# AdaLN transformer block with power-of-two-lag attention and block-quantised feed-forward layer

A Trainium2 kernel in raw Bass, and a series of changes to it. Each change is traced through the code, then its result is given.

The kernel runs `B` batches of 512 tokens by 256 channels through a software pipeline over `STEPS`, in which each engine works on different batches in one step. For each lag in `OFFS` the vector engine multiplies a shifted slice of `vT` by softmax weights that the tensor engine has broadcast into PSUM; product 0 goes to `pv_buf[:, BB]` and the others to four ring slots of `pv_buf`. The scalar engine starts `pv_buf[:, A]`, Pool adds the ring slots into `A` or `BB` and merges the halves, and in the last batch the vector engine shares these adds. The tensor engine then projects `A` (in the last batch, which has no merge, `A` and `BB`) with the gated output weights, and the residual, second norm, quantisation and feed-forward stages follow. All order between engines and DMAs comes from hand-placed counting semaphores such as `s_pv`, `s_add` and `s_acc0`.

## The inputs

The reference program's inputs, by name, type and shape:

~~~text
L0_attn_x: float32 [8, 512, 256]
L0_attn_Wq: float32 [256, 256]
L0_attn_bq: float32 [256]
L0_attn_Wk: float32 [256, 256]
L0_attn_bk: float32 [256]
L0_attn_Wv: float32 [256, 256]
L0_attn_bv: float32 [256]
L0_attn_Wo: float32 [256, 256]
L0_attn_bo: float32 [256]
L0_ffn_weight: float32 [256, 256]
L0_ffn_bias: float32 [256]
L0_c: float32 [8, 256]
L0_wmod: float32 [256, 1536]
~~~

## The kernel

This version passes the check below. Parts that the changes do not touch are left out, as marked.

~~~python
from contextlib import ExitStack
import concourse.bass as bass
from concourse import mybir
ALU = mybir.AluOpType
ACT = mybir.ActivationFunctionType
F32 = mybir.dt.float32
F32R = mybir.dt.float32r
BF16 = mybir.dt.bfloat16
F8 = mybir.dt.float8e4
AX_X = mybir.AxisListType.X
P = 128
HEADS = 16
LN_EPS = 1e-5
BLOCK = 32
FP6_MAX = 7.5
MX_EPS = 1e-30
TO_E4M3 = 64.0
TIE_DOWN = -(2.0 ** -21) / TO_E4M3
def adaln_block(nc, x, wq, bq, wk, bk, wv, bv, wo, bo, wf, bf, cond, wmod, out):
    B, L, D = x.shape
    NT = L // P
    NC = D // P
    DH = D // HEADS
    HC = HEADS // NC
    INV_SCALE = 1.0 / float(DH) ** 0.5
    NB = D // BLOCK
    MODS = wmod.shape[1] // D
    assert P % DH == 0 and L == 512 and D == 256
    OFFS = [0]
    while 2 * max(OFFS[-1], 1) < L or OFFS[-1] == 0:
        OFFS.append(max(1, 2 * OFFS[-1]))
    NO = len(OFFS)
    assert NO == 10
    SLOT = [2 * (n % 4) + n // 4 for n in range(8)] + [8, 10]
    NS = 11
    REST = NS
    SLOTS = NS + 1
    SCOL = 192
    CHUNKS = SLOTS // 4
    ORDER = [0, 1, 2, REST] + list(range(3, NO))
    NORD = len(ORDER)
    REST_AT = ORDER.index(REST)
    SETS = [[0, 1, 2, 3], [4, 5, 6, 7], [8, 9]]
    A, BB, RING = 0, 1, 2
    NRING = 4
    MERGE = NO
    ADDS = [1, 2, 3, 4, 5, 6, MERGE, 7, 8, 9]
    INTO_A = [2, 4, 6, 7, 8, 9, MERGE]
    NADD = len(ADDS)
    LAST_POOL = [2, 3, 4, 5]
    LAST_DVE = [1, 6, 7, 8, 9]
    GA, GB, CB, SB = range(4)
    NROWS = 4
    NSPLIT = 3
    NX1 = 3
    rows_dram = nc.dram_tensor("mod_rows", [B, NROWS, D], F32, kind="Internal")
    cols_dram = nc.dram_tensor("mod_cols", [B, P, 2 * NC], F32, kind="Internal")
    bias_dram = nc.dram_tensor("gated_biases", [B, NSPLIT, 2, D], BF16, kind="Internal")
    bq_dram = nc.dram_tensor("q_bias_rows", [1, NSPLIT, D], BF16, kind="Internal")
    with ExitStack() as ctx:
        def sb(name, shape, dt=F32):
            return ctx.enter_context(nc.sbuf_tensor(name, shape, dt))
        def sem(name):
            return ctx.enter_context(nc.semaphore(name))
        ps01, ps23, ps45, ps67 = (ctx.enter_context(nc.psum_tensor(f"ps{i}", [P, 2, 512], F32)) for i in range(4))
        ident = sb("ident", [P, P])
        sel_sum = sb("sel_sum", [P, 2, NC, 32])
        sel_bc = sb("sel_bc", [P, 4, NC, P], F32R)
        tie = sb("tie", [P, 1])
        minus_half = sb("minus_half", [P, NT])
        ones3 = sb("ones3", [NSPLIT, L], BF16)
        w_raw = sb("w_raw", [P, 5, NC, D])
        wT = sb("wT", [P, 5, NC, D])
        bias_rows = sb("bias_rows", [2 * NC, P])
        bias_cols = sb("bias_cols", [P, 2 * NC])
        bq_split = sb("bq_split", [1, NSPLIT, D], BF16)
        bias_q = sb("bias_q", [NSPLIT, D], BF16)
        wf_amax = sb("wf_amax", [P, NC * NB])
        wf_scale = sb("wf_scale", [P, NC * NB])
        wf_inv = sb("wf_inv", [P, NC * NB])
        wf_q = sb("wf_q", [P, NC * D], F8)
        siluT = sb("siluT", [P, NC, B])
        pv_buf = sb("pv_buf", [P, RING + NRING, NC, L])
        wmod_sb = pv_buf[:, 0:3, :, :].rearrange("p a c l -> p (a c l)").rearrange("p (k n) -> p k n", k=NC)
        mod = pv_buf[0:B, 3:5, :, :].rearrange("p a c l -> p (a c l)")[:, 0:MODS * D].rearrange("b (m n) -> b m n", n=D)
        split8 = sb("split8", [B, NSPLIT, 2, D], BF16)
        bias_att = sb("bias_att", [NSPLIT, D], BF16)
        bias_ffn = sb("bias_ffn", [NSPLIT, D], BF16)
        rows8 = sb("rows8", [B, NROWS, D])
        cols8 = sb("cols8", [P, B, 2 * NC])
        row_ga = sb("row_ga", [P, 1, D])
# ... lines 92 to 107 left out
        mean2, diff2 = (sb(nm, [P, NT]) for nm in ("mean2", "diff2"))
        prod = sb("prod", [P, NO, NC, L])
        s_sb = sb("s_sb", [P, L])
        s2_sb = sb("s2_sb", [64, L])
# ... lines 112 to 126 left out
        x1_norm = sb("x1_norm", [P, NT, D])
        h2 = sb("h2", [P, NT, D])
        amax = sb("amax", [P, NT * NB])
        mx_scale = sb("mx_scale", [P, NT * NB])
        mx_inv = sb("mx_inv", [P, NT * NB])
        zq = sb("zq", [P, NT * D])
        q8 = sb("q8", [P, NT * D], F8)
        xd = zq[:, :].rearrange("p (t c) -> p t c", c=D)
        xdT = sb("xdT", [P, NC, L])
        outb = sb("outb", [P, NT, D])
        cond_sb, cond_e, cond_r, silu = (h2[0:B, i, :] for i in range(NT))
        brow = zq[0:B, 0:2 * D].rearrange("b (i c) -> b i c", c=D)
        bq_row, bq_rest = (zq[0:1, i * D:i * D + D] for i in (2, 3))
        sgn, mag = outb[0:B, 0:2, :], outb[0:B, 2:4, :]
        gated8, rest8 = (xdT[0:B, i, :].rearrange("b (i c) -> b i c", c=D) for i in range(2))
        s_cond = sem("condition_loaded")
        s_small = sem("small_loaded")
        s_bqrow = sem("q_bias_loaded")
        s_bqs = sem("q_bias_split")
        s_bqout = sem("q_bias_spilled")
        s_bq = sem("q_bias_rows_loaded")
        s_brow = sem("bias_rows_loaded")
        s_w_in = [sem(f"{nm}_loaded") for nm in ("wq", "wk", "wv", "wo", "wf")]
        s_wmod = [sem(f"wmod_{nm}_loaded") for nm in ("columns", "rows")]
        s_spill = sem("modulation_spilled")
        s_const = sem("constants_made")
        s_cset = sem("setup_dve_step")
        s_aset = sem("setup_act_step")
        s_pset = sem("setup_pe_step")
        s_selbc = sem("sel_bc_made")
        s_wTe = sem("weights_transposed")
# ... lines 158 to 185 left out
        s_T = sem("scores_by_token")
        s_sm = sem("softmax_dve_step")
        s_max = sem("max_ready")
        s_em = sem("exp_of_max_ready")
        s_d = sem("scores_less_max")
        s_e = sem("exps_ready")
        s_w = sem("weights_normalised")
        s_hi = sem("weights_high_part")
        s_lo = sem("weights_split")
        s_wrp = sem("weight_rows_in_psum")
        s_wr = sem("weight_rows_ready")
        s_bc = sem("weights_broadcast")
        s_acc0 = sem("acc_started")
        s_pv = sem("pv_product_done")
        s_add = sem("pv_pool_added")
        s_addl = sem("pv_last_dve_added")
        s_wog = sem("wo_gated")
        s_wfg = sem("wf_gated")
        s_yp = sem("y_in_psum")
        s_x1 = sem("x1_ready")
        s_post = sem("post_dve_step")
        s_x1n = sem("x1_norm_ready")
        s_mod = sem("x1_norm_scaled")
        s_h2 = sem("h2_ready")
        s_z = sem("zq_ready")
        s_q8 = sem("q8_ready")
        s_xd = sem("xd_ready")
        s_xdTp = sem("xdT_in_psum")
        s_xdT = sem("xdT_ready")
        s_ffp = sem("ffn_in_psum")
        s_outb = sem("out_ready")
        CONST_SUM = 6 + 4 * NC
        CONST_BC = CONST_SUM + 3
        CONST_ALL = CONST_BC + NO - 1
        SETUP_COLS, SETUP_MOD, SETUP_ROWS, SETUP_WF = 6, 7, 14, 20
        NBQ, NGATED = 5, 5
        NLN1, NRS1, NLN2, NLN2D, NRS2 = 3, 2, 3, 3, 2
        NPOST = 3
        NSM = 5
        TILE = [(t // 2, (t % 2) * D) for t in range(NT)]
        LAST = B - 1
        STEPS = range(-3, B + 3)
        def has(i):
            return 0 <= i < B
        def upto(i):
            return min(max(i, 0), B)
        def by_token(ps):
            return ps[:, :, :].rearrange("p k (t c) -> p (k t) c", c=D)
        def over(small, n):
            return small.unsqueeze(2).broadcast_to([small.shape[0], small.shape[1], n])
        def ring(n):
            return pv_buf[:, RING + (n - 1) % NRING]
        def adds_before(b, n):
            return NADD * b + ADDS.index(n) + 1
        def last_adds(n):
            return NADD * LAST + LAST_POOL.index(n) + 1
        def modulate(engine, ops, b):
            engine.wait_ge(s_rowm, 16 * b + 16)
            engine.wait_ge(s_x1n, b + 1)
            ops.tensor_tensor(x1_norm[:, :, :], x1_norm[:, :, :], rows_mod[:, 0:1, :].broadcast_to([P, NT, D]),
                              ALU.mult).then_inc(s_mod, 1)
            engine.wait_ge(s_mod, b + 1)
            if b > 0:
                engine.wait_ge(s_z, b)
            ops.tensor_tensor(h2[:, :, :], x1_norm[:, :, :], rows_mod[:, 1:2, :].broadcast_to([P, NT, D]),
                              ALU.add).then_inc(s_h2, 1)
        block = ctx.enter_context(nc.Block())
        @block.sync
        def _(sp):
            def tokens(ap):
                return ap.rearrange("(t p) c -> p t c", p=P)
            sp.dma_start(cond_sb[:, :], cond).then_inc(s_cond, 16)
            sp.dma_start(bq_row[:, :], bq.rearrange("(o c) -> o c", o=1)).then_inc(s_bqrow, 16)
            for i, bias in enumerate((bk, bv)):
                sp.dma_start(bias_rows[NC * i:NC * i + NC, :], bias.rearrange("(c p) -> c p", p=P)).then_inc(s_small, 16)
            wmod_v = wmod.rearrange("(k p) n -> p k n", p=P)
            n_cols = 2 * D
            sp.dma_start(wmod_sb[:, :, 0:n_cols], wmod_v[:, :, 0:n_cols]).then_inc(s_wmod[0], 16)
            sp.dma_start(x_in[:, :, :], tokens(x[0])).then_inc(s_xin, 16)
            def weight(i):
                v = (wq, wk, wv, wo, wf)[i]
                sp.dma_start(w_raw[:, i, :, :], v.rearrange("(c p) k -> p c k", p=P)).then_inc(s_w_in[i], 16)
            for i in (1, 0, 2):
                weight(i)
            sp.dma_start(wmod_sb[:, :, n_cols:], wmod_v[:, :, n_cols:]).then_inc(s_wmod[1], 16)
            sp.wait_ge(s_bqs, NBQ)
            sp.dma_start(bq_dram.ap(), bq_split[:, :, :]).then_inc(s_bqout, 16)
# ... lines 273 to 279 left out
            def load_x(b):
                sp.wait_ge(s_xnorm, b)
                sp.dma_start(x_in[:, :, :], tokens(x[b])).then_inc(s_xin, 16)
            def load_cols(b):
                sp.wait_ge(s_hT, b)
                sp.dma_start(cols[:, :], cols_dram.ap()[b]).then_inc(s_cols, 16)
            def load_rows_mod(b):
                if b > 0:
                    sp.wait_ge(s_h2, b)
                sp.dma_start(rows_mod[:, :, :], rows_dram.ap()[b, CB:SB + 1].partition_broadcast(P)).then_inc(s_rowm, 16)
            def load_row_gb(b):
                if b > 0:
                    sp.wait_ge(s_wfg, b)
                sp.dma_start(row_gb[:, :, :], rows_dram.ap()[b, GB:GB + 1].partition_broadcast(P)).then_inc(s_rowgb, 16)
            def load_row_ga(b):
                if b > 0:
                    sp.wait_ge(s_wog, b)
                sp.dma_start(row_ga[:, :, :], rows_dram.ap()[b, GA:GA + 1].partition_broadcast(P)).then_inc(s_rowga, 16)
            def load_bias_att(b):
                if b > 0:
                    sp.wait_ge(s_yp, b)
                sp.dma_start(bias_att[:, :], bias_dram.ap()[b, :, 0]).then_inc(s_batt, 16)
            def load_bias_ffn(b):
                if b > 0:
                    sp.wait_ge(s_ffp, 2 * b)
                sp.dma_start(bias_ffn[:, :], bias_dram.ap()[b, :, 1]).then_inc(s_bffn, 16)
            def load_x_res(b):
                sp.wait_ge(s_x1, b)
                sp.dma_start(x_res[:, :, :], tokens(x[b])).then_inc(s_xres, 16)
            def store(b):
                sp.wait_ge(s_outb, 2 * b + 2)
                sp.dma_start(tokens(out[b]), outb[:, :, :]).then_inc(s_out, 16)
# ... lines 312 to 350 left out
            sp.wait_ge(s_out, 16 * B)
        @block.gpsimd
        def _(pool):
            nc.gpsimd.memset(ident[:, :], 0.0).then_inc(s_const, 1)
            pool.wait_ge(s_const, 1)
            nc.gpsimd.affine_select(out=ident[:, :], in_=ident[:, :], compare_op=ALU.not_equal, fill=1.0, base=0,
                                    pattern=[[-1, P]], channel_multiplier=1).then_inc(s_const, 1)
            nc.gpsimd.memset(tie[:, :], TIE_DOWN).then_inc(s_const, 1)
            nc.gpsimd.memset(minus_half[:, :], -0.5).then_inc(s_const, 1)
            nc.gpsimd.memset(sel_sum[:, :, :, :], 1.0).then_inc(s_const, 1)
            nc.gpsimd.memset(ones3[:, :], 1.0).then_inc(s_const, 1)
            pool.wait_ge(s_const, 6)
            n = 6
            for half_ in range(2):
                for c in range(NC):
                    base = 16 * half_ + HC * c
                    v = sel_sum[:, half_, c, :]
                    nc.gpsimd.affine_select(out=v, in_=v, compare_op=ALU.is_ge, fill=0.0, base=DH * base,
                                            pattern=[[-DH, 32]], channel_multiplier=1).then_inc(s_const, 1)
                    n += 1
                    pool.wait_ge(s_const, n)
                    nc.gpsimd.affine_select(out=v, in_=v, compare_op=ALU.is_ge, fill=0.0, base=DH - 1 - DH * base,
                                            pattern=[[DH, 32]], channel_multiplier=-1).then_inc(s_const, 1)
                    n += 1
            assert n == CONST_SUM
            nc.gpsimd.memset(sel_bc_f[:, :, :, :], 0.0).then_inc(s_const, 1)
            for part in range(2):
                pool.wait_ge(s_const, CONST_SUM + 1 + part)
                v = sel_bc_f[:, :, :, :].rearrange("p s c (g k) -> p s (c g) k", k=DH)
                nc.gpsimd.affine_select(out=v, in_=v, compare_op=ALU.not_equal, fill=1.0, base=-16 * part,
                                        pattern=[[-32, 4], [-1, HEADS], [0, DH]],
                                        channel_multiplier=1).then_inc(s_const, 1)
            for n in range(1, NO):
                nc.gpsimd.memset(prod[:, n, :, 0:OFFS[n]], 0.0).then_inc(s_const, 1)
            def split_gated_biases():
                pool.wait_ge(s_cset, SETUP_ROWS)
                nc.gpsimd.tensor_copy(split8[:, 0], gated8[:, :, :]).then_inc(s_split, 1)
                pool.wait_ge(s_split, 1)
                nc.gpsimd.tensor_tensor(rest8[:, :, :], gated8[:, :, :], split8[:, 0], ALU.subtract).then_inc(s_split, 1)
                pool.wait_ge(s_split, 2)
                nc.gpsimd.tensor_copy(split8[:, 1], rest8[:, :, :]).then_inc(s_split, 1)
                pool.wait_ge(s_split, 3)
                nc.gpsimd.tensor_tensor(rest8[:, :, :], rest8[:, :, :], split8[:, 1], ALU.subtract).then_inc(s_split, 1)
                pool.wait_ge(s_split, 4)
                nc.gpsimd.tensor_copy(split8[:, 2], rest8[:, :, :]).then_inc(s_split, 1)
            def gate_projection(b):
                pool.wait_ge(s_rowga, 16 * b + 16)
                if b == 0:
                    pool.wait_ge(s_wTe, 4)
                else:
                    pool.wait_ge(s_yp, b)
                nc.gpsimd.tensor_tensor(wo_g[:, :, :], wT[:, 3, :, :],
                                        row_ga[:, :, :].broadcast_to([P, NC, D]), ALU.mult).then_inc(s_wog, 1)
            def gate_ffn(b):
                pool.wait_ge(s_rowgb, 16 * b + 16)
                if b == 0:
                    pool.wait_ge(s_wTe, 5)
                else:
                    pool.wait_ge(s_ffp, 2 * b)
                nc.gpsimd.tensor_tensor(wf_g[:, :, :], wT[:, 4, :, :],
                                        row_gb[:, :, :].broadcast_to([P, NC, D]), ALU.mult).then_inc(s_wfg, 1)
            def rstd_before(b):
                pool.wait_ge(s_var1, b + 1)
                if b > 0:
                    pool.wait_ge(s_xnorm, b)
                nc.gpsimd.tensor_tensor(rstd1[:, :], var1[:, :], minus_half[:, :], ALU.pow).then_inc(s_rs1, 1)
                pool.wait_ge(s_rs1, NRS1 * b + 1)
                nc.gpsimd.tensor_tensor(shift1[:, :], negmean1[:, :], rstd1[:, :], ALU.mult).then_inc(s_rs1, 1)
            def rstd_after(b):
                pool.wait_ge(s_var2, b + 1)
                nc.gpsimd.tensor_tensor(rstd2[:, :], var2[:, :], minus_half[:, :], ALU.pow).then_inc(s_rs2, 1)
                pool.wait_ge(s_rs2, NRS2 * b + 1)
                nc.gpsimd.tensor_tensor(shift2[:, :], negmean2[:, :], rstd2[:, :], ALU.mult).then_inc(s_rs2, 1)
            def add(b, n):
                i = ADDS.index(n)
                to_a = n in INTO_A
                o = 0 if n == MERGE else OFFS[n]
                if n != MERGE:
                    pool.wait_ge(s_pv, NO * b + n + 1)
                if to_a:
                    pool.wait_ge(s_acc0, b + 1)
                if i:
                    pool.wait_ge(s_add, NADD * b + i)
                dst = pv_buf[:, A if to_a else BB, :, o:L]
                src = pv_buf[:, BB] if n == MERGE else ring(n)
                nc.gpsimd.tensor_tensor(dst, dst, src[:, :, o:L], ALU.add).then_inc(s_add, 1)
            def add_last(n):
                pool.wait_ge(s_pv, NO * LAST + n + 1)
                if n == LAST_POOL[0]:
                    pool.wait_ge(s_acc0, LAST + 1)
                else:
                    pool.wait_ge(s_add, last_adds(n) - 1)
                o = OFFS[n]
                dst = pv_buf[:, A, :, o:L]
                nc.gpsimd.tensor_tensor(dst, dst, ring(n)[:, :, o:L], ALU.add).then_inc(s_add, 1)
            for b in STEPS:
                if b == 0:
                    split_gated_biases()
                if has(b - 2) and b - 2 != LAST:
                    modulate(pool, nc.gpsimd, b - 2)
                if has(b - 3):
                    gate_ffn(b - 3)
                if has(b):
                    gate_projection(b)
                if has(b + 3):
                    rstd_before(b + 3)
                if has(b) and b != LAST:
                    for n in ADDS[0:3]:
                        add(b, n)
                    if has(b - 1):
                        rstd_after(b - 1)
                    for n in ADDS[3:]:
                        add(b, n)
                if b == LAST:
                    rstd_after(b - 1)
                    for n in LAST_POOL:
                        add_last(n)
                if b - 1 == LAST:
                    rstd_after(LAST)
        @block.tensor
        def _(pe):
            pe.wait_ge(s_const, 3)
            pe.wait_ge(s_cset, 3)
            for k in range(NC):
                mm = nc.tensor.transpose(ps23[:, 0, B * k:B * k + B], silu[:, P * k:P * k + P], ident[0:B, 0:B])
            mm.then_inc(s_pset, 1)
            def modulation(dst, j):
                for k in range(NC):
                    mm = nc.tensor.matmul(dst, siluT[:, k, :], wmod_sb[:, k, 512 * j:512 * j + 512],
                                          start=(k == 0), stop=(k == NC - 1))
                return mm
            pe.wait_ge(s_aset, 2)
            pe.wait_ge(s_wmod[0], 16)
            modulation(ps45[0:B, 0, :], 0).then_inc(s_pset, 1)
            pe.wait_ge(s_cset, 5)
            for j in range(2 * NC):
                mm = nc.tensor.transpose(ps23[:, 1, B * j:B * j + B], mod[:, j // NC, P * (j % NC):P * (j % NC) + P],
                                         ident[0:B, 0:B])
            pe.wait_ge(s_small, 32)
            mm = nc.tensor.transpose(ps23[:, 1, 64:64 + 2 * NC], bias_rows[:, :], ident[0:2 * NC, 0:2 * NC])
            mm.then_inc(s_pset, 1)
            def weight_transposes(i):
                if i < 4:
                    pe.wait_ge(s_w_in[i], 16)
                if i == 3:
                    pe.wait_ge(s_wTe, 3)
                if i == 4:
                    pe.wait_ge(s_cset, SETUP_WF)
                    pe.wait_ge(s_pv, NO)
                ps = (ps01, ps67, ps45, ps45, ps45)[i]
                for k in range(NC):
                    for c in range(NC):
                        mm = nc.tensor.transpose(ps[:, k, P * c:P * c + P], w_raw[:, i, c, P * k:P * k + P],
                                                 ident[:, :])
                mm.then_inc(s_pset, 1)
            def other_modulation():
                pe.wait_ge(s_wmod[1], 16)
                pe.wait_ge(s_wTe, 2)
                modulation(ps67[0:B, 0, :], 1)
                modulation(ps67[0:B, 1, :], 2).then_inc(s_pset, 1)
            for i in range(3):
                weight_transposes(i)
            def h_transposes(b):
                pe.wait_ge(s_xnorm, b + 1)
                if b == 0:
                    pe.wait_ge(s_cset, SETUP_COLS)
                else:
                    pe.wait_ge(s_v, 2 * b)
                for t in range(NT):
                    for c in range(NC):
                        mm = nc.tensor.transpose(ps23[:, c, P * t:P * t + P], x_norm[:, t, P * c:P * c + P],
                                                 ident[:, :])
                mm.then_inc(s_hTp, 1)
            def k_rows(b, j):
                if j == 0:
                    pe.wait_ge(s_hT, b + 1)
                    if b == 0:
                        pe.wait_ge(s_wTe, 3)
                for k in range(NC):
                    mm = nc.tensor.matmul(ps23[:, j, :], wT[:, 1, k, P * j:P * j + P], hT[:, k, :],
                                          start=(k == 0), stop=(k == NC - 1))
                mm.then_inc(s_kp, 1)
            def q_rows(b):
                if b == 0:
                    pe.wait_ge(s_bq, 16)
                    pe.wait_ge(s_const, 6)
                else:
                    pe.wait_ge(s_prod, NO * b)
                for j in range(NC):
                    nc.tensor.matmul(ps01[:, j, :], bias_q[:, P * j:P * j + P], ones3[:, :], start=True, stop=False)
                    for k in range(NC):
                        mm = nc.tensor.matmul(ps01[:, j, :], wT[:, 0, k, P * j:P * j + P], hT[:, k, :],
                                              start=False, stop=(k == NC - 1))
                mm.then_inc(s_q, 1)
            def v_rows(b, j):
                if b == 0:
                    pe.wait_ge(s_k, NC)
                else:
                    pe.wait_ge(s_wr, CHUNKS * (b - 1) + (3, 2)[j])
                for k in range(NC):
                    mm = nc.tensor.matmul(ps23[:, j, :], wT[:, 2, k, P * j:P * j + P], hT[:, k, :],
                                          start=(k == 0), stop=(k == NC - 1))
                mm.then_inc(s_vp, 1)
            def head_sums(b, which):
                pe.wait_ge(s_prod, NO * b + max(SETS[which]) + 1)
                if which == 0:
                    pe.wait_ge(s_k, NC * upto(b + 2))
# ... lines 558 to 570 left out
            def scores_by_token(b):
                pe.wait_ge(s_s, 2 * b + 2)
                if b == 0:
                    pe.wait_ge(s_cset, SETUP_MOD)
                else:
                    pe.wait_ge(s_pv, NO * (b - 1) + NO - 1)
                for t in range(NT):
                    col = SCOL * (t % 2)
                    nc.tensor.transpose(ps67[:, t // 2, col:col + P], s_sb[:, P * t:P * t + P], ident[:, :])
                    mm = nc.tensor.transpose(ps67[:, t // 2, col + P:col + SCOL], s2_sb[:, P * t:P * t + P],
                                             ident[0:64, 0:64])
                mm.then_inc(s_T, 1)
# ... lines 583 to 596 left out
            def broadcast(b, k):
                s = REST if ORDER[k] == REST else SLOT[ORDER[k]]
                ps = (ps45, ps67)[k % 2]
                if k == 0:
# ... lines 601 to 603 left out
                    else:
                        pe.wait_ge(s_pv, NO * b)
                    if b == 1:
                        pe.wait_ge(s_wTe, 5)
# ... lines 608 to 611 left out
                if k >= 2:
                    if ORDER[k - 2] == REST:
                        pe.wait_ge(s_acc0, b + 1)
                    else:
                        pe.wait_ge(s_pv, NO * b + ORDER[k - 2] + 1)
                pe.wait_ge(s_wr, CHUNKS * b + s // 4 + 1)
                for c in range(NC):
# ... lines 619 to 621 left out
            def project(b):
# ... lines 623 to 625 left out
                else:
                    pe.wait_ge(s_pv, NO * b + NO - 1)
                for k2 in range(2):
                    nc.tensor.matmul(ps67[:, k2, :].rearrange("p (t c) -> p t c", c=D), ones3[:, 0:P],
                                     bias_att[:, :].unsqueeze(1).broadcast_to([NSPLIT, 2, D]), start=True, stop=False)
                pe.wait_ge(s_wog, b + 1)
                def add_up(part, last):
                    for t in range(NT):
                        k2, col = TILE[t]
                        for k in range(NC):
                            mm = nc.tensor.matmul(ps67[:, k2, col:col + D], pv_buf[:, part, k, P * t:P * t + P],
                                                  wo_g[:, k, :], start=False,
                                                  stop=last and t % 2 == 1 and k == NC - 1)
                    return mm
                if b == LAST:
                    pe.wait_ge(s_add, last_adds(LAST_POOL[-1]))
                    add_up(A, False)
                    pe.wait_ge(s_addl, len(LAST_DVE))
                    mm = add_up(BB, True)
                else:
                    pe.wait_ge(s_add, NADD * (b + 1))
                    mm = add_up(A, True)
                mm.then_inc(s_yp, 1)
            def xd_transposes(b):
                pe.wait_ge(s_xd, b + 1)
                pe.wait_ge(s_pv, NO * upto(b + 3))
                for t in range(NT):
                    for c in range(NC):
                        mm = nc.tensor.transpose(ps45[:, c, P * t:P * t + P], xd[:, t, P * c:P * c + P], ident[:, :])
                mm.then_inc(s_xdTp, 1)
            def ffn(b, half_):
                if half_ == 0:
# ... lines 658 to 661 left out
                    if b > 0:
                        pe.wait_ge(s_outb, 2 * b)
                else:
                    pe.wait_ge(s_outb, 2 * b + 1)
                nc.tensor.matmul(ps23[:, 0, :].rearrange("p (t c) -> p t c", c=D), ones3[:, 0:P],
# ... lines 667 to 721 left out
                    ffn(b - 3, 0)
                if pre:
                    head_sums(b + 1, 1)
                if main:
                    broadcast(b, 9)
                if post:
                    ffn(b - 3, 1)
                if pre:
                    head_sums(b + 1, 2)
                if main:
                    broadcast(b, 10)
                if pre:
                    scores_by_token(b + 1)
        @block.scalar
        def _(act):
            act.wait_ge(s_cond, 16)
            nc.scalar.activation(cond_e[:, :], cond_sb[:, :], ACT.Exp, scale=-1.0).then_inc(s_aset, 1)
            act.wait_ge(s_pset, 1)
            nc.scalar.activation(siluT[:, :, :], ps23[:, 0, 0:NC * B].rearrange("p (k b) -> p k b", b=B),
                                 ACT.Copy).then_inc(s_aset, 1)
            def evacuate_weight(i):
                act.wait_ge(s_pset, 4 + i + (i >= 3))
                ps = (ps01, ps67, ps45, ps45, ps45)[i]
                nc.scalar.activation(wT[:, i, :, :], ps[:, :, 0:D], ACT.Copy).then_inc(s_wTe, 1)
            def norm(src, dst, rstd, shift, done):
                for t in range(NT):
                    ins = nc.scalar.activation(dst[:, t, :], src[:, t, :], ACT.Identity,
                                               scale=rstd[:, t:t + 1], bias=shift[:, t:t + 1])
                ins.then_inc(done, 1)
            def sums_before(b):
                act.wait_ge(s_xin, 16 * b + 16)
                for t in range(NT):
                    ins = nc.scalar.activation(dump[:, t, :], x_in[:, t, :], ACT.Identity, accum_out=sum1[:, t:t + 1])
                ins.then_inc(s_ln1, 1)
# ... lines 756 to 767 left out
            def norm_before(b):
                act.wait_ge(s_rs1, NRS1 * (b + 1))
                if b > 0:
                    act.wait_ge(s_hTp, b)
                norm(x_in, x_norm, rstd1, shift1, s_xnorm)
            def sums_after(b):
                act.wait_ge(s_x1, b + 1)
                for t in range(NT):
                    ins = nc.scalar.activation(dump[:, t, :], x1[:, b % NX1, t, :], ACT.Identity,
                                               accum_out=sum2[:, t:t + 1])
                ins.then_inc(s_ln2, 1)
# ... lines 779 to 790 left out
            def norm_after(b):
                act.wait_ge(s_rs2, NRS2 * (b + 1))
                if b > 0:
                    act.wait_ge(s_h2, b)
                norm(x1[:, b % NX1], x1_norm, rstd2, shift2, s_x1n)
            def h_modulated(b):
                act.wait_ge(s_hTp, b + 1)
                if b == 0:
                    act.wait_ge(s_cset, SETUP_COLS)
                    mod_cols = cols8[:, 0, :]
                else:
                    act.wait_ge(s_cols, 16 * b)
                    mod_cols = cols
                for c in range(NC):
                    ins = nc.scalar.activation(hT[:, c, :], ps23[:, c, :], ACT.Identity,
                                               scale=mod_cols[:, NC + c:NC + c + 1], bias=mod_cols[:, c:c + 1])
                ins.then_inc(s_hT, 1)
            def evacuate_k(b, j):
                act.wait_ge(s_kp, NC * b + j + 1)
                if b > 1:
                    act.wait_ge(s_prod, NO * (b - 1))
                nc.scalar.activation(kT[:, b % 2, j, :], ps23[:, j, :], ACT.Identity,
                                     bias=bias_cols[:, j:j + 1]).then_inc(s_k, 1)
            def evacuate_v(b):
                if b > 1:
                    act.wait_ge(s_pv, NO * (b - 1))
                    act.wait_ge(s_acc0, b - 1)
                for i, c in enumerate((1, 0)):
                    act.wait_ge(s_vp, NC * b + i + 1)
                    nc.scalar.activation(vT[:, b % 2, c, :], ps23[:, c, :], ACT.Identity,
                                         bias=bias_cols[:, NC + c:NC + c + 1],
                                         accum_out=v_sum[:, b % 2, c:c + 1]).then_inc(s_v, 1)
            def evacuate_xd(b):
                act.wait_ge(s_xdTp, b + 1)
                if b > 0:
                    act.wait_ge(s_ffp, 2 * b)
                for c in range(NC):
                    ins = nc.scalar.activation(xdT[:, c, :], ps45[:, c, :], ACT.Copy)
                ins.then_inc(s_xdT, 1)
            def start_acc(b):
                act.wait_ge(s_bc, NORD * b + REST_AT + 1)
                act.wait_ge(s_v, 2 * b + 2)
                if b > 0:
                    act.wait_ge(s_yp, b)
                for c in range(NC):
                    ins = nc.scalar.activation(pv_buf[:, A, c, :], ps67[:, c, :], ACT.Copy,
                                               scale=v_sum[:, b % 2, c:c + 1])
                ins.then_inc(s_acc0, 1)
            for b in STEPS:
                main, pre, ahead, norm1 = has(b), has(b + 1), has(b + 2), has(b + 3)
# ... lines 841 to 906 left out
        def _(dve):
            def chain(s, per, b):
                k = [0]
                def link(ins):
                    k[0] += 1
                    ins.then_inc(s, 1)
                    dve.wait_ge(s, per * b + k[0])
                return link, k
# ... lines 915 to 969 left out
            def last_variance():
# ... lines 971 to 981 left out
                link(nc.vector.scalar_tensor_tensor(out=diff2[:, :], in0=diff2[:, :], scalar=0.25, in1=diff2[:, :],
                                                    op0=ALU.mult, op1=ALU.mult))
                nc.vector.tensor_tensor(var2[:, :], var2[:, :], diff2[:, :], ALU.add).then_inc(s_var2, 1)
                assert k[0] == NLN2D
            def qk_product(b, n):
                if n == 0:
                    dve.wait_ge(s_q, b + 1)
                    dve.wait_ge(s_k, NC * (b + 1))
                    if b > 0:
                        dve.wait_ge(s_sp, 2 * b)
                o = OFFS[n]
                nc.vector.tensor_tensor(prod[:, n, :, o:L], ps01[:, :, o:L], kT[:, b % 2, :, 0:L - o],
                                        ALU.mult).then_inc(s_prod, 1)
            def residual(b):
                dve.wait_ge(s_yp, b + 1)
                dve.wait_ge(s_xres, 16 * b + 16)
                nc.vector.tensor_tensor(x1[:, b % NX1], by_token(ps67), x_res[:, :, :], ALU.add).then_inc(s_x1, 1)
            def block_maxima(b):
                link, k = chain(s_post, NPOST, b)
                dve.wait_ge(s_h2, b + 1)
                link(nc.vector.tensor_reduce(amax[:, :], h2[:, :, :].rearrange("p t (g k) -> p (t g) k", k=BLOCK), AX_X,
                                             ALU.max, apply_absolute_value=True))
                link(nc.vector.tensor_scalar(mx_scale[:, :], amax[:, :], TO_E4M3 / FP6_MAX, TO_E4M3 * MX_EPS,
                                             ALU.mult, ALU.max))
                nc.vector.reciprocal(mx_inv[:, :], mx_scale[:, :]).then_inc(s_post, 1)
                assert k[0] == NPOST - 1
            def quantise(b):
                dve.wait_ge(s_post, NPOST * b + NPOST)
                if b > 0:
                    dve.wait_ge(s_xdTp, b)
                nc.vector.tensor_tensor(zq[:, :].rearrange("p (g k) -> p g k", k=BLOCK),
                                        h2[:, :, :].rearrange("p t (g k) -> p (t g) k", k=BLOCK),
                                        over(mx_inv[:, :], BLOCK), ALU.mult).then_inc(s_z, 1)
            def dequantise(b):
                dve.wait_ge(s_q8, b + 1)
                nc.vector.tensor_tensor(xd[:, :, :].rearrange("p t (g k) -> p (t g) k", k=BLOCK),
                                        q8[:, :].rearrange("p (g k) -> p g k", k=BLOCK),
                                        over(mx_scale[:, :], BLOCK), ALU.mult).then_inc(s_xd, 1)
            def result(b, half_):
                dve.wait_ge(s_ffp, 2 * b + half_ + 1)
                if b > 0 and half_ == 0:
                    dve.wait_ge(s_out, 16 * b)
                t = slice(2 * half_, 2 * half_ + 2)
                nc.vector.tensor_tensor(outb[:, t, :], ps23[:, 0, :].rearrange("p (t c) -> p t c", c=D),
                                        x1[:, b % NX1, t, :], ALU.add).then_inc(s_outb, 1)
            def scores_view(k2, order):
                v = ps67[:, k2, 0:2 * SCOL].rearrange("p (t s h) -> p t s h", t=2, h=HEADS)[:, :, 0:NS, :]
                return v.rearrange(f"p t s h -> {order}")
            def softmax_max(b):
                link, k = chain(s_sm, NSM, b)
# ... lines 1032 to 1043 left out
            def per_head(v, n):
                return v[:, :, :].unsqueeze(2).broadcast_to([P, NT, n, HEADS])
            def softmax_weights(b):
                link, k = chain(s_sm, NSM, b)
# ... lines 1048 to 1051 left out
                link(nc.vector.tensor_reduce(z_sum[:, :, :], w[:, :, 0:NS, :].rearrange("p t s h -> p t h s"), AX_X,
                                             ALU.add))
                link(nc.vector.scalar_tensor_tensor(out=z_all[:, :, :], in0=em[:, :, :], scalar=float(L),
                                                    in1=z_sum[:, :, :], op0=ALU.mult, op1=ALU.add))
                link(nc.vector.reciprocal(z_inv[:, :, :], z_all[:, :, :]))
                nc.vector.tensor_tensor(w[:, :, REST, :], em[:, :, :], z_inv[:, :, :], ALU.mult)
# ... lines 1058 to 1060 left out
            def softmax_low(b):
                dve.wait_ge(s_hi, b + 1)
                nc.vector.tensor_tensor(w_split[:, :, :, 1, :], w[:, :, :, :],
                                        w_split[:, :, :, 0, :].bitcast(F32), ALU.subtract).then_inc(s_lo, 1)
            def pv_product(b, n):
                o = OFFS[n]
                k = ORDER.index(n)
                ps = (ps45, ps67)[k % 2]
                dve.wait_ge(s_bc, NORD * b + k + 1)
                if n == 0:
                    dve.wait_ge(s_v, 2 * b + 2)
                    if b > 0:
                        dve.wait_ge(s_add, adds_before(b - 1, MERGE))
                    dst = pv_buf[:, BB]
                else:
                    if n == 1 and b > 0:
                        dve.wait_ge(s_add, NADD * b)
                    if n > NRING:
                        if b == LAST:
                            if n - NRING in LAST_DVE:
                                dve.wait_ge(s_addl, LAST_DVE.index(n - NRING) + 1)
                            else:
                                dve.wait_ge(s_add, last_adds(n - NRING))
                        else:
                            dve.wait_ge(s_add, adds_before(b, n - NRING))
                    dst = ring(n)
                nc.vector.tensor_tensor(dst[:, :, o:L], ps[:, :, o:L], vT[:, b % 2, :, 0:L - o],
                                        ALU.mult).then_inc(s_pv, 1)
            def add_last(n):
                o = OFFS[n]
                i = LAST_DVE.index(n)
                dve.wait_ge(s_pv, NO * LAST + n + 1)
                if i:
                    dve.wait_ge(s_addl, i)
                dst = pv_buf[:, BB, :, o:L]
                nc.vector.tensor_tensor(dst, dst, ring(n)[:, :, o:L], ALU.add).then_inc(s_addl, 1)
            for b in STEPS:
                main, pre = has(b), has(b + 1)
                def qk(*ns):
                    if pre:
                        for n in ns:
                            qk_product(b + 1, n)
                def pv(n):
                    if main:
                        pv_product(b, n)
                        if b == LAST and n - 1 in LAST_DVE:
                            add_last(n - 1)
# ... lines 1108 to 1157 left out
_INS = ["L0_attn_x", "L0_attn_Wq", "L0_attn_bq", "L0_attn_Wk", "L0_attn_bk", "L0_attn_Wv", "L0_attn_bv", "L0_attn_Wo",
        "L0_attn_bo", "L0_ffn_weight", "L0_ffn_bias", "L0_c", "L0_wmod"]
def kernel(**inputs):
# ... lines 1161 to 1165 left out
    for name in _INS:
        a = np.ascontiguousarray(inputs[name])
        arrays[f"in_{name}"] = a
        args.append(nc.dram_tensor(f"in_{name}", a.shape, mybir.dt.from_np(a.dtype), kind="ExternalInput").ap())
    out = nc.dram_tensor("out_x", arrays["in_L0_attn_x"].shape, F32, kind="ExternalOutput").ap()
    adaln_block(nc, *args, out)
    r = run_bass_kernel_spmd(nc, [arrays], core_ids=[0])
    return r.results[0]["out_x"]
~~~

## The check

Each version is built for the chip and then run in the instruction-level simulator with its race detector on. The run must end, and the outputs must be finite and agree with the reference within bounds. A version can fail by a data race (a PSUM bank conflict among them), a semaphore race, a deadlock, NaN or inf, wrong values, a read of memory that it has not written, or a refusal by the build. The simulator fills memory that was never written with NaN and refuses most reads of bytes that still belong to an earlier tile.

## Change 1, to the kernel above

~~~diff
--- before.py
+++ after.py
@@ -44,8 +44,9 @@
     A, BB, RING = 0, 1, 2
     NRING = 4
     MERGE = NO
-    ADDS = [1, 2, 3, 4, 5, 6, MERGE, 7, 8, 9]
-    INTO_A = [2, 4, 6, 7, 8, 9, MERGE]
+    ADDS = [1, 3, 5, 6, MERGE, 7, 8, 9]
+    DMA_ADDS = [2, 4]
+    INTO_A = [2, 5, 6, 7, 8, 9, MERGE]
     NADD = len(ADDS)
     LAST_POOL = [2, 3, 4, 5]
     LAST_DVE = [1, 6, 7, 8, 9]
@@ -198,6 +199,7 @@
         s_acc0 = sem("acc_started")
         s_pv = sem("pv_product_done")
         s_add = sem("pv_pool_added")
+        s_addd = sem("pv_dma_added")
         s_addl = sem("pv_last_dve_added")
         s_wog = sem("wo_gated")
         s_wfg = sem("wf_gated")
@@ -237,6 +239,8 @@
             return pv_buf[:, RING + (n - 1) % NRING]
         def adds_before(b, n):
             return NADD * b + ADDS.index(n) + 1
+        def dma_adds(b, n):
+            return 16 * (len(DMA_ADDS) * b + DMA_ADDS.index(n) + 1)
         def last_adds(n):
             return NADD * LAST + LAST_POOL.index(n) + 1
         def modulate(engine, ops, b):
@@ -427,13 +431,24 @@
                 o = 0 if n == MERGE else OFFS[n]
                 if n != MERGE:
                     pool.wait_ge(s_pv, NO * b + n + 1)
-                if to_a:
-                    pool.wait_ge(s_acc0, b + 1)
+                if n == 5:
+                    pool.wait_ge(s_addd, dma_adds(b, 2))
+                if n == MERGE:
+                    pool.wait_ge(s_addd, dma_adds(b, 4))
                 if i:
                     pool.wait_ge(s_add, NADD * b + i)
                 dst = pv_buf[:, A if to_a else BB, :, o:L]
                 src = pv_buf[:, BB] if n == MERGE else ring(n)
                 nc.gpsimd.tensor_tensor(dst, dst, src[:, :, o:L], ALU.add).then_inc(s_add, 1)
+            def dma_add(b, n):
+                pool.wait_ge(s_pv, NO * b + n + 1)
+                if n == 2:
+                    pool.wait_ge(s_acc0, b + 1)
+                else:
+                    pool.wait_ge(s_add, adds_before(b, 3))
+                o = OFFS[n]
+                nc.gpsimd.dma_start(pv_buf[:, A if n in INTO_A else BB, :, o:L], ring(n)[:, :, o:L],
+                                    accum_op=ALU.add).then_inc(s_addd, 16)
             def add_last(n):
                 pool.wait_ge(s_pv, NO * LAST + n + 1)
                 if n == LAST_POOL[0]:
@@ -455,11 +470,13 @@
                 if has(b + 3):
                     rstd_before(b + 3)
                 if has(b) and b != LAST:
-                    for n in ADDS[0:3]:
-                        add(b, n)
+                    add(b, 1)
+                    dma_add(b, 2)
+                    add(b, 3)
+                    dma_add(b, 4)
                     if has(b - 1):
                         rstd_after(b - 1)
-                    for n in ADDS[3:]:
+                    for n in ADDS[2:]:
                         add(b, n)
                 if b == LAST:
                     rstd_after(b - 1)
@@ -1081,6 +1098,8 @@
                                 dve.wait_ge(s_addl, LAST_DVE.index(n - NRING) + 1)
                             else:
                                 dve.wait_ge(s_add, last_adds(n - NRING))
+                        elif n - NRING in DMA_ADDS:
+                            dve.wait_ge(s_addd, dma_adds(b, n - NRING))
                         else:
                             dve.wait_ge(s_add, adds_before(b, n - NRING))
                     dst = ring(n)
~~~

The change takes products 2 and 4 out of the Pool adds and accumulates them by `dma_start` with `accum_op`, both counted on `s_addd`. Two things are to be checked: whether `s_add` and `s_acc0` order each accumulating DMA after the earlier writes of its half of `pv_buf`, and whether `s_addd` reaching `dma_adds(b, 2)` means that the DMA of product 2 has landed in full.

`start_acc(b)` writes `A` and raises `s_acc0`. `dma_add(b, 2)` waits for `s_acc0` at `b + 1`, and no Pool add of batch `b` into `A` precedes it, because 1 and 3 go to `BB`. `BB` is written by product 0 and then by the adds of 1 and 3. `dma_add(b, 4)` waits for `adds_before(b, 3)`, which is `8 * b + 2`, so both adds are done. Each DMA starts after the earlier writes of its half.

Both DMAs add 16 to the one `s_addd`; in batch 0 the two counts are 16 and 32. Pool issues product 2's DMA, `add(b, 3)` and product 4's DMA with no wait on `s_addd` between them, so both can be in flight. The Trainium skill's DMA page says that the 16 engines post their +1 independently, and that two DMAs on one semaphore can fill each other's count.

`pv_product(0, 6)` waits on the vector engine for 16 before it overwrites the slot of `ring(2)`. Increments of product 4's DMA can complete that 16 while product 2's DMA still reads the slot.

Verdict: it fails with a semaphore race.

Result: the version failed with a semaphore race.

~~~text
SemaphoreRace: DVE (I-2847) waits for semaphore $164 pv_dma_added >= 16, which can be met by Pool (I-291) (incremented it to 16) and also by Pool (I-297) (incremented it to 32): on hardware the wait may pass after either.
~~~

## Change 2, to the kernel above

~~~diff
--- before.py
+++ after.py
@@ -139,7 +139,6 @@
         bq_row, bq_rest = (zq[0:1, i * D:i * D + D] for i in (2, 3))
         sgn, mag = outb[0:B, 0:2, :], outb[0:B, 2:4, :]
         gated8, rest8 = (xdT[0:B, i, :].rearrange("b (i c) -> b i c", c=D) for i in range(2))
-        s_cond = sem("condition_loaded")
         s_small = sem("small_loaded")
         s_bqrow = sem("q_bias_loaded")
         s_bqs = sem("q_bias_split")
@@ -254,7 +253,7 @@
         def _(sp):
             def tokens(ap):
                 return ap.rearrange("(t p) c -> p t c", p=P)
-            sp.dma_start(cond_sb[:, :], cond).then_inc(s_cond, 16)
+            sp.dma_start(cond_sb[:, :], cond).then_inc(s_small, 16)
             sp.dma_start(bq_row[:, :], bq.rearrange("(o c) -> o c", o=1)).then_inc(s_bqrow, 16)
             for i, bias in enumerate((bk, bv)):
                 sp.dma_start(bias_rows[NC * i:NC * i + NC, :], bias.rearrange("(c p) -> c p", p=P)).then_inc(s_small, 16)
@@ -486,7 +485,7 @@
             for j in range(2 * NC):
                 mm = nc.tensor.transpose(ps23[:, 1, B * j:B * j + B], mod[:, j // NC, P * (j % NC):P * (j % NC) + P],
                                          ident[0:B, 0:B])
-            pe.wait_ge(s_small, 32)
+            pe.wait_ge(s_small, 48)
             mm = nc.tensor.transpose(ps23[:, 1, 64:64 + 2 * NC], bias_rows[:, :], ident[0:2 * NC, 0:2 * NC])
             mm.then_inc(s_pset, 1)
             def weight_transposes(i):
@@ -734,7 +733,7 @@
                     scores_by_token(b + 1)
         @block.scalar
         def _(act):
-            act.wait_ge(s_cond, 16)
+            act.wait_ge(s_small, 16)
             nc.scalar.activation(cond_e[:, :], cond_sb[:, :], ACT.Exp, scale=-1.0).then_inc(s_aset, 1)
             act.wait_ge(s_pset, 1)
             nc.scalar.activation(siluT[:, :, :], ps23[:, 0, 0:NC * B].rearrange("p (k b) -> p k b", b=B),
~~~

The change removes `s_cond` and counts the load of `cond_sb` on `s_small`, together with the two loads of `bias_rows`. Two things are to be checked: whether `s_small` at 48 means that both parts of `bias_rows` have landed before the transpose, and whether `s_small` at 16 means that `cond_sb` has landed before the `Exp` reads it.

Three loads now count on `s_small`: `cond_sb`, then `bias_rows` for `bk` and for `bv`. Each adds 16, so their total is 48, and no other printed line increments it. The tensor engine's `pe.wait_ge(s_small, 48)` needs every increment of all three, so both parts of `bias_rows` have landed before the transpose reads them.

The scalar engine's `act.wait_ge(s_small, 16)` stands before the `Exp` that reads `cond_sb`. SP issues the three loads, with the `bq_row` load among them, without a wait in between, so all can be in flight together. The DMA page of the Trainium skill states that a DMA issued from SP uses k engines, and that the sequencer writes the other 16 − k increments at once, before any data has landed.

Each `bias_rows` load has `NC` = 2 rows, so k is 2 and 14 increments arrive immediately. The two give 28, which passes a wait for 16 with nothing from `cond_sb` landed. The count 16 does not name the first load, and `Exp` can read `cond_sb` before its data.

Verdict: it fails with a semaphore race.

Result: the version failed with a semaphore race.

~~~text
SemaphoreRace: Activation (I-2084) waits for semaphore $100 small_loaded >= 16, which can be met by SP (I-52) (incremented it to 16) and also by SP (I-55) (incremented it to 48): on hardware the wait may pass after either.
~~~

## Change 3, to the kernel above

~~~diff
--- before.py
+++ after.py
@@ -44,8 +44,9 @@
     A, BB, RING = 0, 1, 2
     NRING = 4
     MERGE = NO
-    ADDS = [1, 2, 3, 4, 5, 6, MERGE, 7, 8, 9]
-    INTO_A = [2, 4, 6, 7, 8, 9, MERGE]
+    ADDS = [1, 3, 5, 6, MERGE, 7, 8, 9]
+    DMA_ADDS = [2, 4]
+    INTO_A = [2, 5, 6, 7, 8, 9, MERGE]
     NADD = len(ADDS)
     LAST_POOL = [2, 3, 4, 5]
     LAST_DVE = [1, 6, 7, 8, 9]
@@ -198,6 +199,7 @@
         s_acc0 = sem("acc_started")
         s_pv = sem("pv_product_done")
         s_add = sem("pv_pool_added")
+        s_addd = {n: sem(f"pv_dma_added_{n}") for n in DMA_ADDS}
         s_addl = sem("pv_last_dve_added")
         s_wog = sem("wo_gated")
         s_wfg = sem("wf_gated")
@@ -427,13 +429,24 @@
                 o = 0 if n == MERGE else OFFS[n]
                 if n != MERGE:
                     pool.wait_ge(s_pv, NO * b + n + 1)
-                if to_a:
-                    pool.wait_ge(s_acc0, b + 1)
+                if n == 5:
+                    pool.wait_ge(s_addd[2], 16 * b + 16)
+                if n == MERGE:
+                    pool.wait_ge(s_addd[4], 16 * b + 16)
                 if i:
                     pool.wait_ge(s_add, NADD * b + i)
                 dst = pv_buf[:, A if to_a else BB, :, o:L]
                 src = pv_buf[:, BB] if n == MERGE else ring(n)
                 nc.gpsimd.tensor_tensor(dst, dst, src[:, :, o:L], ALU.add).then_inc(s_add, 1)
+            def dma_add(b, n):
+                pool.wait_ge(s_pv, NO * b + n + 1)
+                if n == 2:
+                    pool.wait_ge(s_acc0, b + 1)
+                else:
+                    pool.wait_ge(s_add, adds_before(b, 3))
+                o = OFFS[n]
+                nc.gpsimd.dma_start(pv_buf[:, A if n in INTO_A else BB, :, o:L], ring(n)[:, :, o:L],
+                                    accum_op=ALU.add).then_inc(s_addd[n], 16)
             def add_last(n):
                 pool.wait_ge(s_pv, NO * LAST + n + 1)
                 if n == LAST_POOL[0]:
@@ -455,11 +468,13 @@
                 if has(b + 3):
                     rstd_before(b + 3)
                 if has(b) and b != LAST:
-                    for n in ADDS[0:3]:
-                        add(b, n)
+                    add(b, 1)
+                    dma_add(b, 2)
+                    add(b, 3)
+                    dma_add(b, 4)
                     if has(b - 1):
                         rstd_after(b - 1)
-                    for n in ADDS[3:]:
+                    for n in ADDS[2:]:
                         add(b, n)
                 if b == LAST:
                     rstd_after(b - 1)
@@ -1081,6 +1096,8 @@
                                 dve.wait_ge(s_addl, LAST_DVE.index(n - NRING) + 1)
                             else:
                                 dve.wait_ge(s_add, last_adds(n - NRING))
+                        elif n - NRING in DMA_ADDS:
+                            dve.wait_ge(s_addd[n - NRING], 16 * b + 16)
                         else:
                             dve.wait_ge(s_add, adds_before(b, n - NRING))
                     dst = ring(n)
~~~

The change accumulates products 2 and 4 by `dma_start` from the Pool queue instead of Pool adds, with one semaphore per product in `s_addd`. Two things are to be checked: whether each `s_addd[n]` has at most one DMA in flight when its count is waited on, and whether no other access touches `A` or `BB` while a DMA accumulates into it.

`s_addd[2]` and `s_addd[4]` are each raised by one `dma_start` per batch but the last, 16 at a time, and every wait is for `16 * b + 16`. Pool runs `add(b, 5)` and the merge, which wait for these counts, before it issues the DMAs of batch `b + 1`. So the waits of `pv_product` 6 and 8 are completed only by batch `b`'s own DMA, and these products then overwrite `ring(2)` and `ring(4)` after the reads. The last batch takes the `b == LAST` branch and uses neither semaphore.

DMA 2 enters `A` after `s_acc0` reaches `b + 1`. Adds 1 and 3 go to `BB`; the first Pool write of `A` is `add(b, 5)`, which waits for `s_addd[2]`, and the later adds chain on `s_add`. `project` waits for all eight adds.

DMA 4 enters `BB` after `s_add` reaches `8 * b + 2`, that is, after adds 1 and 3. Adds 5 and 6 go to `A`, the merge waits for `s_addd[4]`, and the next product 0 waits for the merge. Each half is left alone while its DMA accumulates.

Verdict: it passes the check.

Result: the version passed the check.
